# A change to a kernel

A Trainium2 kernel in raw Bass. Each change is traced through the code before it is run; then its result is given, and at the end why.

## The inputs

From the reference program:

~~~python
kernel_name = 'mk_conv_seq_d2_conv_nchw512_r2_c64233'
~~~

The reference program's inputs, by name, type and shape:

~~~text
x: float32 [8, 256, 48, 48]
L0_conv_Wk: float32 [256, 256]
L0_conv_bk: float32 [256]
L0_conv_Wq: float32 [256, 256]
L0_conv_bq: float32 [256]
L0_conv_Wv: float32 [256, 256]
L0_conv_bv: float32 [256]
L0_conv_Wp: float32 [256, 256]
L0_conv_bp: float32 [256]
L1_conv_w_qkv: float32 [768, 256]
L1_conv_w_dw: float32 [768, 1, 5, 5]
L1_conv_w_pw: float32 [96, 8, 8]
L1_conv_w_proj: float32 [256, 512]
L1_conv_bn_gamma: float32 [256]
L1_conv_bn_beta: float32 [256]
~~~

## The kernel

This version passes the check below. Parts that the changes do not touch are left out, as marked.

~~~python
from contextlib import ExitStack
import concourse.bass as bass
from concourse import mybir
from concourse.alu_op_type import AluOpType as ALU
ACT = mybir.ActivationFunctionType
F32 = mybir.dt.float32
F32R = mybir.dt.float32r
AX = mybir.AxisListType
P = 128
NIMG, C, H, W = 8, 256, 48, 48
HW = H * W
CT = C // P
CHUNK = 8 * W
NCH = HW // CHUNK
HEADS0, HD0 = 8, 32
PAIR = 2 * P
NPAIR = HW // PAIR
DIM, SCALE5 = 8, 5
NU = 6
# ... lines 20 to 22 left out
NG = 8
PY, PX = H // 2, W // 4
PLANE = PY * PX
ROW = PX + 1
PADDED = (PY + 1) * ROW
COLUMNS = (2, 3, 0, 1)
NB = 16
HB = NB // 2
KROWS = 3
OUTS = DIM * NG
WINDOW = PY * ROW
DT, AG = -(-NG * PADDED // P), HW // (2 * P)
# ... lines 35 to 42 stand in the diff
def wait_count(eng, sem, value):
    if isinstance(value, int) and value <= 0:
        return
    eng.wait_ge(sem, value)
# ... lines 47 to 50 left out
def cut(array, *shapes):
    pieces, first = [], 0
    for shape in shapes:
        size = 1
        for n in shape:
            size *= n
        names = "abc"[:len(shape)]
        pieces.append(array[:, first:first + size].rearrange(
            f"p ({' '.join(names)}) -> p {' '.join(names)}", **{k: n for k, n in zip(names, shape)}))
        first += size
    return pieces
def phase_l0(nc, dram, sem):
    with ExitStack() as ctx:
        def sb(name, shape, dtype=F32):
            return ctx.enter_context(nc.sbuf_tensor(name, shape, dtype))
        def ps(name, shape):
            return ctx.enter_context(nc.psum_tensor(name, shape, F32))
# ... lines 68 to 105 left out
        x_in, x_out = (x_in0, x_in1), (x_out0, x_out1)
        NW = 5
# ... lines 108 to 112 left out
        def piece(array, par, s):
# ... lines 114 to 119 left out
        def _(sp):
# ... lines 121 to 144 left out
        def _(pe):
# ... lines 146 to 153 left out
            def image(n, par):
# ... lines 155 to 200 left out
                def turn_queries(g):
# ... lines 202 to 206 left out
                    for t in range(2):
                        for h in range(CT):
                            src = qs[:, g, t, 4 * h:4 * h + 4, :].rearrange("p a b -> p (a b)")
# ... lines 210 to 256 left out
        def _(act):
# ... lines 258 to 265 left out
            def image(n, par, it, nxt):
# ... lines 267 to 280 left out
                for m in range(CT):
                    act.wait_ge(nmax_ready, n * CT + m + 1)
                    nc.scalar.activation(keys[:, m, :], keys[:, m, :], ACT.Exp, bias=nmax[:, m:m + 1],
                                         accum_out=ksum[:, m:m + 1]).then_inc(exp_done, 1)
# ... lines 285 to 317 left out
        def _(pool):
# ... lines 319 to 324 left out
            def image(n, par, nxt):
                for g in range(NPAIR):
                    pool.wait_ge(q_recip, n * NPAIR + g + 1)
                    qh = qs[:, g].rearrange("p t h d -> p (t h) d")
                    nc.gpsimd.tensor_tensor(qh, qh, qrc[:, g % 2].rearrange("p (h o) -> p h o", o=1).to_broadcast(
                        [P, 2 * HEADS0, HD0]), ALU.mult).then_inc(q_ready, 1)
                if nxt:
                    for s in range(PIECES):
                        low(n + 1, 1 - par, s)
# ... lines 334 to 341 left out
        def _(dve):
# ... lines 343 to 345 left out
            def image(n, par):
# ... lines 347 to 376 left out
                def add_x(g):
                    dve.wait_ge(x_filled, n * NPAIR + g + 1)
                    for m in range(CT):
                        xt = xs[:, par, m, g * PAIR:(g + 1) * PAIR]
                        last = nc.vector.scalar_tensor_tensor(out=xt, in0=kx[:, g % 2, m * PAIR:(m + 1) * PAIR],
# ... lines 382 to 420 left out
def phase_l1(nc, dram, sem, bnst, q, x1, work, early):
    with ExitStack() as ctx:
        def sb(name, shape, dtype=F32):
            return ctx.enter_context(nc.sbuf_tensor(name, shape, dtype))
        def ps(name, shape):
# ... lines 426 to 465 stand in the diff
        Y_CHUNKS = {1: (0, 1), 2: (2, 3), 3: (4, 5)}
        SPREADS = {(0, 5): range(0, 2), (0, 6): range(2, 5), (0, 7): range(5, 8),
                   **{(1, j): range(8 + 2 * j, 10 + 2 * j) for j in range(NG)}}
        spread_raw = stage.rearrange("p h j n -> p (h j n)")[:, 0:8 * P].rearrange("p (c j h) -> p c j h", c=2, j=4)
        def inner(b, plane):
            first = plane * PADDED + ROW
            return qpad[:, b, first:first + WINDOW].rearrange("p (r c) -> p r c", c=ROW)[
                :, :, (0 if plane % 4 >= 2 else 1):(PX if plane % 4 >= 2 else PX + 1)]
# ... lines 474 to 482 stand in the diff
            return (cv if k % 4 < 2 else tr)[:, k % 2]
        def shares(groups, first, last):
            return [range(groups * max(0, min(c, last) - first) // (last - first),
                          groups * max(0, min(c + 1, last) - first) // (last - first)) for c in range(NG)]
        def unit_at(i, u):
            return (i, u) if u < NU else (i + 1, u - NU)
# ... lines 489 to 496 stand in the diff
                sp.dma_start(dst[:], dram[name]).then_inc(w_in, 16)
            def replicate(i, u):
                n = NU // 2 * i + u // 2
                sp.wait_ge(pj_freed, i * (NU * NG) + (u + 1) * NG)
# ... lines 501 to 503 left out
                             ).then_inc(padded_out[u % 2], 16)
                sp.wait_ge(padded_out[u % 2], (n + 1) * 16)
                wait_count(sp, cv_filled, i * (NU * NG) + (u - 1) * NG)
# ... lines 507 to 537 stand in the diff
            def store_y(at, chunks):
                span = slice(chunks[0] * CHUNK, (chunks[-1] + 1) * CHUNK)
                sp.dma_start(image_of(dram["y"], at)[:, :, span], q[:, 2:4, span]).then_inc(y_out, 16)
            replicate(0, 0)
            replicate(0, 1)
            for i in range(NIMG):
# ... lines 544 to 552 stand in the diff
                if x is not None:
                    sp.dma_start(x, dram["x1"][n]).then_inc(loaded, 16)
        @block.tensor
        def _(pe):
            pe.wait_ge(w_first, 16 * NFIRST)
            def project(i, u, chunks=range(NG)):
                if u == 0:
                    pe.wait_ge(x_in, 16 * i + 16)
                for c in chunks:
                    g = i * (NU * NG) + u * NG + c
                    wait_count(pe, pj_freed, g - 1)
# ... lines 564 to 567 left out
                    mm.then_inc(pj_filled, 1)
            def convolve(i, u, j):
                if j == 0:
                    pe.wait_ge(rep_in[u % 2], reps_at(i, u))
                if j % 4 == 0:
                    pe.wait_ge(wc_ready, 2 * (i * NU + u) + j // 4 + 1)
                wait_count(pe, cv_freed, i * (NU * NG) + u * NG + j - 1)
                if 2 <= u <= 4 and j == 0:
                    wait_count(pe, y_freed, 2 * NCH * i - (10, 6, 2)[u - 2])
                for dy in range(KROWS):
                    for b in range(2):
                        first = (2 * j + b) * PADDED + dy * ROW
                        window = rep[:, u % 2, first:first + WINDOW].rearrange("p (r c) -> p r c", c=ROW)[:, :, 0:PX]
                        mm = nc.tensor.matmul(cv[64 * b:64 * b + 64, j % 2, :PLANE],
                                              wc[:, 2 * j + b, dy].rearrange("p c o -> p (c o)"), window,
# ... lines 583 to 595 stand in the diff
                                              start=(g == 0 and t == 0), stop=(g == last and t == tiles_of(p, g)[-1]))
                    mm.then_inc(vk_step, 1)
                for g in groups:
                    if g == 0 and source == 0:
# ... lines 600 to 616 stand in the diff
                        step(g - 1)
                    if g == last:
                        step(g)
            def turn_product(i, p):
                pe.wait_ge(vkm_ready, 4 * i + p + 1)
                if p == 1:
                    pe.wait_ge(sa_freed, 4 * i + p)
                else:
                    wait_count(pe, sb_freed, 4 * i + p)
                nc.tensor.transpose(ao[:, 0:P], vkm[:, p % 2, :], ident[:]).then_inc(sa_filled, 1)
            def project_product(i, p):
                pe.wait_ge(sa_freed, 4 * i + max(p + 1, 2))
                wait_count(pe, sb_freed, 4 * i + p)
                nc.tensor.matmul(ao[:, P:P + C], vkmT[:, p % 2, :], wproj[:, slot_of(p), :],
                                 start=True, stop=True, skip_group_check=True).then_inc(sb_filled, 1)
            def denominators(i, d):
                if d == 0:
# ... lines 634 to 641 stand in the diff
                for e in range(2):
                    for j in range(4):
# ... lines 644 to 647 left out
                mm.then_inc(den_filled, 1)
            def spread_out(i, ks):
                for k in ks:
                    c, j = k // 4, k % 4
                    d = c // 2
                    if k % 8 == 0:
                        pe.wait_ge(rhi_ready, i * NDEN + d + 1)
                        pe.wait_ge(rlo_ready, i * NDEN + d + 1)
                    if i is last_image:
                        wait_count(pe, bc_freed, 4 * NCH * i + (k - 3 if k >= 4 else 0))
                    else:
                        if k == 0:
                            pe.wait_ge(tr_freed, (i + 1) * NTR + DG)
                        wait_count(pe, bc_freed, 4 * NCH * i + (k - 1 if k >= 2 else 0))
                    nc.tensor.matmul(bc_bank(i, k)[:, :CHUNK], spread[:, c % 2, j, :], rhi[:, d % 2, :],
                                     start=True, stop=False)
                    nc.tensor.matmul(bc_bank(i, k)[:, :CHUNK], spread[:, c % 2, j, :], rlo[:, d % 2, :],
                                     start=False, stop=True).then_inc(bc_filled, 1)
# ... lines 666 to 672 stand in the diff
                        k = 2 * c + m
                        if c >= chunks[0] + 2:
                            pe.wait_ge(y_freed, 2 * NCH * i + k - 3)
# ... lines 676 to 679 left out
            def image(i, prev, nxt):
                for u in range(NU):
                    if u == 0 and not prev:
                        product(i, 0, range(DG))
# ... lines 684 to 707 stand in the diff
                        if u == 0 and prev:
                            if c == 1:
                                denominators(i - 1, 2)
                            spread_out(i - 1, SPREADS.get((u, c), ()))
                    if u in Y_CHUNKS and prev:
# ... lines 713 to 724 stand in the diff
            pe.wait_ge(spread_ready, 1)
            image(0, False, True)
# ... lines 727 to 732 stand in the diff
            denominators(last_image, 2)
            spread_out(last_image, range(8, 4 * NCH))
            output(last_image, range(NCH), None)
        @block.scalar
        def _(act):
            act.wait_ge(zeroed, 1)
            def project(i, u, chunks=range(NG)):
# ... lines 740 to 750 stand in the diff
                    act.wait_ge(pj_filled, i * (NU * NG) + u * NG + c + 1)
                    nc.scalar.copy(inner(u % 2, c), pj[:, c % 2, :PLANE].rearrange("p (r c) -> p r c", c=PX)
                                   ).then_inc(pj_freed, 1)
            def copy_queries(i, u):
                act.wait_ge(pj_freed, i * (NU * NG) + (u + 1) * NG)
                wait_count(act, y_filled, 2 * NCH * i)
                for l in range(0, NG, 2):
                    first = l * PADDED + ROW + (0 if l % 4 >= 2 else 1)
                    pair = qpad[:, u % 2, first:first + 2 * PADDED].rearrange("p (l n) -> p l n", l=2)[:, :, 0:WINDOW]
                    op = nc.scalar.activation(
                        q[:, HALVES[u], l * PLANE:(l + 2) * PLANE].rearrange("p (l r c) -> p l r c", l=2, r=PY),
                        pair.rearrange("p l (r c) -> p l r c", c=ROW)[:, :, :, 0:PX], ACT.Relu)
# ... lines 763 to 790 stand in the diff
                nc.scalar.copy(rhi[:, d % 2, :], rcp[:, (d % 2) * CHUNK:(d % 2 + 1) * CHUNK]).then_inc(rhi_ready, 1)
            def turn_product(i, p):
                act.wait_ge(sa_filled, 4 * i + p + 1)
                nc.scalar.copy(vkmT[:, p % 2, :], ao[:, 0:P]).then_inc(sa_freed, 1)
            def project_product(i, p):
                act.wait_ge(sb_filled, 4 * i + p + 1)
                if not (isinstance(i, int) and i == 0):
                    act.wait_ge(y_filled, 2 * NCH * i)
                nc.scalar.copy(mt[:, slot_of(p), :], ao[:, P:P + C]).then_inc(sb_freed, 1)
            def output(i, chunks):
                for c in chunks:
                    for m in range(CT):
                        act.wait_ge(y_filled, 2 * NCH * i + 2 * c + 2)
                        nc.scalar.copy(q[:, 2 + m, c * CHUNK:(c + 1) * CHUNK], y_bank(2 * c + m)[:, :CHUNK]
                                       ).then_inc(y_freed, 1)
            def image(i, prev, nxt):
                for u in range(NU):
                    if u == 0 and not prev:
                        product(i, 0, range(DG))
# ... lines 810 to 831 stand in the diff
                        if u == 0 and prev and c in (0, 3):
                            round_reciprocals(i - 1, c // 3)
                    if u in Y_CHUNKS and prev:
# ... lines 835 to 848 stand in the diff
            nc.scalar.copy(spread[:], spread_raw).then_inc(spread_ready, 1)
            image(0, False, True)
# ... lines 851 to 856 stand in the diff
        @block.gpsimd
        def _(pool):
            nc.gpsimd.memset(rep[:, :, NB * PADDED:], 0.0)
# ... lines 860 to 903 stand in the diff
                r = rcp[:, (d % 2) * CHUNK:(d % 2 + 1) * CHUNK]
                nc.vector.tensor_scalar(r, ao[:, 0:CHUNK], EPS_ATT, None, ALU.add).then_inc(den_freed, 1)
                dve.wait_ge(den_freed, i * NDEN + d + 1)
                nc.vector.reciprocal(r, r).then_inc(r_ready, 1)
            def normalize(i, ks):
                for k in ks:
                    c, j = k // 4, k % 4
                    dve.wait_ge(bc_filled, 4 * NCH * i + k + 1)
                    qc = q[:, j, c * CHUNK:(c + 1) * CHUNK]
                    nc.vector.tensor_tensor(qc, qc, bc_bank(i, k)[:, :CHUNK], ALU.mult).then_inc(bc_freed, 1)
            def statistics(i, chunks):
                for c in chunks:
                    for m in range(CT):
                        dve.wait_ge(y_freed, 2 * NCH * i + 2 * c + m + 1)
                        nc.vector.bn_stats(bnst_at(i, m, c), q[:, 2 + m, c * CHUNK:(c + 1) * CHUNK]).then_inc(bn_done, 1)
# ... lines 919 to 922 left out
            def image(i, prev):
                weights(i, 0)
                weights(i, 1, [0])
                if prev:
                    for d in range(NDEN):
                        reciprocals(i - 1, d)
                    normalize(i - 1, range(12))
# ... lines 930 to 939 stand in the diff
            reciprocals(last_image, 0)
            reciprocals(last_image, 1)
# ... lines 942 to 945 left out
def phase_out(nc, dram, sem, bnst, q, x1, early):
    with ExitStack() as ctx:
        def sb(name, shape):
            return ctx.enter_context(nc.sbuf_tensor(name, shape, F32))
# ... lines 950 to 961 left out
        y_third, _, load3 = early[2]
        buffers = ((q[:, 2:4, :], x1[:], load0), *early[:2], (y_third, xb[:, 0], load3), (q[:, 0:2, :], xb[:, 1], load4))
        store = (store0, store1, store2, store3, store4)
        NB = len(buffers)
# ... lines 966 to 968 left out
        def _(sp):
# ... lines 970 to 978 left out
        def _(pool):
# ... lines 980 to 985 left out
        def _(act):
# ... lines 987 to 989 left out
            for k in range(NIMG):
                y, _, loaded = buffers[k % NB]
                if k:
                    act.wait_ge(loaded, 32 * (k // NB + (1 if k % NB else 0)))
                for m in range(CT):
                    last = nc.scalar.activation(y[:, m], y[:, m], ACT.Identity, bias=sh[:, m:m + 1], scale=sc[:, m:m + 1])
                last.then_inc(scaled, 1)
        @block.vector
        def _(dve):
# ... lines 999 to 1016 left out
            for k in range(NIMG):
                y, x, _ = buffers[k % NB]
                dve.wait_ge(scaled, k + 1)
                nc.vector.tensor_tensor(y, y, x, ALU.add).then_inc(summed, 1)
def build(nc, dram):
    with ExitStack() as ctx:
        def sem(name):
            return ctx.enter_context(nc.semaphore(name))
# ... lines 1025 to 1028 left out
        work = ctx.enter_context(nc.sbuf_tensor("work", [P, 5 * CT * HW + 2 * CHUNK], F32))
# ... lines 1030 to 1032 left out
        phase_l1(nc, dram, sem, bnst, q, x1, work, early)
        phase_out(nc, dram, sem, bnst, q, x1, early)
def layouts(inputs):
# ... lines 1036 to 1047 left out
    rows = np.array([[3 * DIM * h + DIM * PARTS[u] + d for h in range(16 * HALVES[u], 16 * HALVES[u] + 16)
                      for d in range(DIM)] for u in range(NU)])
    by_dim = rows.reshape(NU, NB, DIM).transpose(0, 2, 1).reshape(NU, P)
# ... lines 1051 to 1057 stand in the diff
        for ry in range(2):
            for xi in range(4):
                for k in range(KROWS):
                    for r in range(2):
                        for xo in range(4):
# ... lines 1063 to 1069 stand in the diff
    out["mask32"] = (k[:, None] // HD0 == k[None] // HD0).astype(np.float32)
    group = np.stack([k % NB, 8 * (k % 2) + 2 * (k // 32) + k // 16 % 2])
    place = DIM * group + np.stack([k // NB, k // 2 % DIM])
# ... lines 1073 to 1077 left out
    row, half = k[:, None, None, None], NB * np.arange(2)[None, :, None, None]
    out["spread"] = ((row // 32 == j[None, None, :, None]) & (row % 32 == half + group[j // 2])).astype(np.float32)
    return {n: np.ascontiguousarray(v) for n, v in out.items()}
def kernel(**inputs):
# ... lines 1082 to 1085 left out
    arrays, dram = {}, {}
    for name, a in layouts(inputs).items():
        arrays[f"in_{name}"] = a
        dram[name] = nc.dram_tensor(f"in_{name}", a.shape, mybir.dt.from_np(a.dtype), kind="ExternalInput").ap()
# ... lines 1090 to 1096 stand in the diff
    got = r.results[0]["out_0"]
    got = got.reshape(NIMG, P, CT, 2, 4, PY, PX)[:, :, :, :, [COLUMNS.index(k) for k in range(4)]]
    return _np.ascontiguousarray(got.transpose(0, 2, 1, 5, 3, 6, 4)).reshape(NIMG, C, H, W)
~~~

## The check

Each version is built for the chip and then run in the instruction-level simulator with its race detector on. The run must end, and the outputs must be finite and agree with the reference within bounds. A version can fail by a data race, a semaphore race, a deadlock, NaN or inf, wrong values, a read of memory that it has not written, or a refusal by the build. The simulator fills memory that was never written with NaN and refuses most reads of bytes that still belong to an earlier tile.

## Change 1, to the kernel above

~~~diff
--- before.py
+++ after.py
@@ -35,8 +35,10 @@
 DG = -(-DT // 2)
 QPAD = DT * P
 PRODUCTS = ((0, 0, 0), (0, 1, 0), (2, 0, 1), (2, 1, 1))
-SEG = (0, DG, DG + AG, 2 * DG + AG)
-NTR = 2 * (DG + AG)
+SEG = (0, None, DG, 2 * DG)
+NTR = 2 * DG
+SPIN = HW // 2
+SPINS = [[lane // 16 * 16 + 2 * k + lane % 2 for lane in range(32)] for k in range(DIM)]
 def slot_of(product):
     _, source, half = PRODUCTS[product]
     return 2 * source + half
@@ -426,40 +428,42 @@
             return ctx.enter_context(nc.psum_tensor(name, shape, F32))
         wqkv = sb("wqkv", [P, CT, NU, P])
         wproj = sb("wproj", [P, 4, C])
-        pwe = sb("pwe", [P, NU, NB, DIM])
-        dwe = sb("dwe", [P, NU, NB, KROWS, NG])
+        taps = sb("taps", [P, 2, NB, DIM + KROWS * NG])
         wc = sb("wc", [P, NB, KROWS, DIM, NG])
         ident = sb("ident1", [P, P])
         mask8 = sb("mask8", [P, 2, P])
         headsel = sb("headsel", [P, 2, 2, 32])
         spread = sb("spread", [P, 2, 4, P], F32R)
-        qpad, rep, kva, stage = cut(work, (2, QPAD), (2, NB * PADDED + ROW), (2, HW), (2, HB // 2, PLANE))
+        qpad, rep, kva, stage, vkraw = cut(work, (2, QPAD), (2, NB * PADDED + ROW), (2, HW), (2, HB // 2, PLANE), (2, P + 1))
         rcp = work[:, 5 * CT * HW:5 * CT * HW + 2 * CHUNK]
         kvT = sb("kvT", [P, 2, 2, 2, P + 1])
-        vkraw = sb("vkraw", [P, 2, P + 1])
         vkm = sb("vkm", [P, 2, P])
         vkmT = sb("vkmT", [P, 2, P])
         dsel = sb("dsel", [P, 4, 2, 32])
         mt = sb("mt1", [P, 4, C])
         rhi = sb("rhi", [P, 2, CHUNK], F32R)
         rlo = sb("rlo", [P, 2, CHUNK], F32R)
+        spun = sb("spun", [P, 2, SPIN])
+        sums = sb("sums", [P, 2, DIM])
+        vkd = sb("vkd", [P, 2, DIM + 1])
         pj = ps("pj", [P, 2, 512])
         cv = ps("cv", [P, 2, 512])
         tr = ps("tr", [P, 2, 512])
         vk = ps("vk", [P, 512])
         ao = ps("ao", [P, 512])
-        (w_in, w_first, x_in, zeroed, ones_set, wc_ready, pj_filled, pj_freed, rep_in0, rep_in1,
-         padded_out0, padded_out1, cv_filled, cv_freed, lay_stored0, lay_stored1, lay_done0, lay_done1, tr_filled, tr_freed, vk_step, vk_freed,
+        (w_in, w_first, taps_in0, taps_in1, x_in, zeroed, ones_set, wc_ready, pj_filled, pj_freed, rep_in0, rep_in1,
+         padded_out0, padded_out1, cv_filled, cv_freed, lay_stored0, lay_stored1, lay_stored2, lay_stored3, lay_done0, lay_done1, lay_done2, lay_done3, spun_ready, spun_summed, vkd_ready, tr_filled, tr_freed, vk_step, vk_freed,
          vkm_ready, dsel_ready, sa_filled, sa_freed, sb_filled, sb_freed, den_filled, den_freed, r_ready,
          bc_filled, bc_freed, q_copied, rhi_ready, rlo_ready, spread_ready, y_filled, y_freed, bn_done, y_out) = (
             sem(f"l1_{n}") for n in (
-                "w_in w_first x_in zeroed ones_set wc_ready pj_filled pj_freed rep_in0 rep_in1 "
-                "padded_out0 padded_out1 cv_filled cv_freed lay_stored0 lay_stored1 lay_done0 lay_done1 tr_filled tr_freed vk_step vk_freed "
+                "w_in w_first taps_in0 taps_in1 x_in zeroed ones_set wc_ready pj_filled pj_freed rep_in0 rep_in1 "
+                "padded_out0 padded_out1 cv_filled cv_freed lay_stored0 lay_stored1 lay_stored2 lay_stored3 lay_done0 lay_done1 lay_done2 lay_done3 spun_ready spun_summed vkd_ready tr_filled tr_freed vk_step vk_freed "
                 "vkm_ready dsel_ready sa_filled sa_freed sb_filled sb_freed den_filled den_freed r_ready "
                 "bc_filled bc_freed q_copied rhi_ready rlo_ready spread_ready y_filled y_freed bn_done y_out").split())
+        taps_in = (taps_in0, taps_in1)
         rep_in, padded_out = (rep_in0, rep_in1), (padded_out0, padded_out1)
-        lay_stored, lay_done = (lay_stored0, lay_stored1), (lay_done0, lay_done1)
-        NFIRST, NW = 3, 5
+        lay_stored, lay_done = ((lay_stored0, lay_stored1), (lay_stored2, lay_stored3)), ((lay_done0, lay_done1), (lay_done2, lay_done3))
+        NFIRST, NW = 1, 5
         last_image = NIMG - 1
         NDEN = NCH // 2
         NREP, NLAY = 16, 16
@@ -474,9 +478,13 @@
         def reps_at(i, u):
             return (NU // 2 * i + u // 2 + 1) * NREP
         def laid_at(i, u):
-            return (NU * i + u + 1) * NLAY
+            return (NU // 2 * i + u // 2 + 1) * NLAY
         def tiles_of(p, g):
             return range(min(2, DT - 2 * g) if PRODUCTS[p][1] == 0 else 2)
+        def raw_slot(p):
+            return 1 if p == 2 else 0
+        def groups_of(p):
+            return DG if PRODUCTS[p][1] == 0 else AG
         def bc_bank(i, k):
             return (cv if i is last_image and k % 4 >= 2 else tr)[:, k % 2]
         def y_bank(k):
@@ -489,8 +497,9 @@
         block = ctx.enter_context(nc.Block())
         @block.sync
         def _(sp):
-            for dst, name in ((wqkv, "wqkv"), (pwe, "pwe"), (dwe, "dwe")):
-                sp.dma_start(dst[:], dram[name]).then_inc(w_first, 16)
+            sp.dma_start(wqkv[:], dram["wqkv"]).then_inc(w_first, 16)
+            for u in range(2):
+                sp.dma_start(taps[:, u], dram["taps"][u]).then_inc(taps_in[u], 16)
             sp.dma_start(x1[:], dram["x1"][0]).then_inc(x_in, 16)
             sp.dma_start(spread_raw, dram["spread"]).then_inc(w_in, 16)
             for dst, name in ((wproj, "wproj"), (ident, "ident"), (mask8, "mask8"), (headsel, "headsel")):
@@ -507,31 +516,41 @@
                 rows = dram["padded"][u % 2]
                 sp.dma_start(rep[:, u % 2, 0:NB * PADDED - 1], bass.AP(
                     rows.tensor, rows.offset, [[NB * PADDED, P // 2], [1, 2], [1, NB * PADDED - 1]])).then_inc(rep_in[u % 2], 16)
-            def lay_out(i, u):
+            def lay_store(i, u):
+                for h in range(2):
+                    sp.wait_ge(cv_freed, i * (NU * NG) + u * NG + 4 * (h + 1))
+                    wait_count(sp, lay_done[u % 2][h], laid_at(i, u - 2))
+                    sp.dma_start(dram["phases"][u % 2, 4 * h:4 * h + 4].rearrange("j p n -> p j n"), stage[:, h]
+                                 ).then_inc(lay_stored[u % 2][h], 16)
+            def lay_load(i, u):
                 part, half = PARTS[u], HALVES[u]
                 dst = kva[:, part - 1] if part else q[:, 2 + half]
-                for h in range(2):
-                    sp.wait_ge(cv_freed, i * (NU * NG) + u * NG + 4 * (h + 1))
-                    wait_count(sp, lay_done[h], laid_at(i, u - 1))
-                    sp.dma_start(dram["phases"][4 * h:4 * h + 4].rearrange("j p n -> p j n"), stage[:, h]
-                                 ).then_inc(lay_stored[h], 16)
                 if part:
-                    wait_count(sp, tr_filled, i * NTR + (SEG[2] if u >= 2 else 0))
+                    wait_count(sp, vkd_ready, 2 * i + (1 if u >= 2 else 0))
                 else:
                     wait_count(sp, y_out, 16 * len(Y_CHUNKS) * i)
                     wait_count(sp, bn_done, 2 * NCH * i)
                 for h in range(2):
-                    sp.wait_ge(lay_stored[h], laid_at(i, u))
-                    sp.dma_start(dst[h:P:2], dram["phases"][4 * h:4 * h + 4].rearrange(
-                        "j (k o) n -> (j k) (o n)", o=NG)).then_inc(lay_done[h], 16)
+                    sp.wait_ge(lay_stored[u % 2][h], laid_at(i, u))
+                    sp.dma_start(dst[h:P:2], dram["phases"][u % 2, 4 * h:4 * h + 4].rearrange(
+                        "j (k o) n -> (j k) (o n)", o=NG)).then_inc(lay_done[u % 2][h], 16)
             def image(i, nxt):
                 for u in range(NU):
-                    lay_out(i, u)
+                    if u + 2 < NU or nxt:
+                        ahead, v = unit_at(i, u + 2)
+                        sp.wait_ge(wc_ready, 2 * (i * NU + u) + 2)
+                        sp.dma_start(taps[:, v % 2], dram["taps"][v]).then_inc(taps_in[v % 2], 16)
+                    lay_store(i, u)
+                    if u not in (2, 3):
+                        lay_load(i, u)
                     if u == 3 and nxt:
                         sp.wait_ge(pj_filled, i * (NU * NG) + NU * NG)
                         sp.dma_start(x1[:], dram["x1"][i + 1]).then_inc(x_in, 16)
                     if u + 2 < NU or nxt:
                         replicate(*unit_at(i, u + 2))
+                    if u == 3:
+                        lay_load(i, 2)
+                        lay_load(i, 3)
                     if u in Y_CHUNKS and i:
                         sp.wait_ge(y_freed, 2 * NCH * (i - 1) + 2 * (Y_CHUNKS[u][-1] + 1))
                         store_y(i - 1, Y_CHUNKS[u])
@@ -544,9 +563,12 @@
                 image(i, i + 1 < NIMG)
             sp.wait_ge(y_out, 16 * len(Y_CHUNKS) * (NIMG - 1))
             sp.wait_ge(cv_filled, NIMG * NU * NG)
-            for h in range(2):
-                sp.wait_ge(lay_done[h], laid_at(NIMG - 1, NU - 1))
-            sp.wait_ge(tr_filled, NIMG * NTR)
+            for u in (NU - 2, NU - 1):
+                for h in range(2):
+                    sp.wait_ge(lay_done[u % 2][h], laid_at(NIMG - 1, u))
+            sp.wait_ge(tr_filled, NIMG * NTR + AG)
+            sp.wait_ge(vkd_ready, 2 * NIMG - 1)
+            sp.wait_ge(dsel_ready, 4 * NIMG)
             sp.wait_ge(q_copied, 2 * NIMG)
             for n, (y, x, loaded) in enumerate(early):
                 sp.dma_start(y, dram["y"][n]).then_inc(loaded, 16)
@@ -583,13 +605,13 @@
                                               start=(dy == 0), stop=(dy == KROWS - 1), skip_group_check=True)
                 mm.then_inc(cv_filled, 1)
             def product(i, p, groups):
-                u, source, half = PRODUCTS[p]
-                last = (DG if source == 0 else AG) - 1
+                u, source, _ = PRODUCTS[p]
                 base = i * NTR + SEG[p]
+                last = groups_of(p) - 1
                 def step(g):
                     pe.wait_ge(tr_freed, base + g + 1)
                     if g == 0:
-                        wait_count(pe, vk_freed, i * 4 + p)
+                        wait_count(pe, vk_freed, 2 * i + (p + 1) // 2)
                         pe.wait_ge(ones_set, 1)
                     for t in tiles_of(p, g):
                         mm = nc.tensor.matmul(vk[:, 0:P + 1], kvT[:, g % 2, 0, t, 0:P], kvT[:, g % 2, 1, t, :],
@@ -600,17 +622,15 @@
                         pe.wait_ge(pj_freed, i * (NU * NG) + (u + 2) * NG)
                     if g == 0 and source == 1:
                         for h in range(2):
-                            pe.wait_ge(lay_done[h], laid_at(i, u + 1))
+                            pe.wait_ge(lay_done[u % 2][h], laid_at(i, u))
+                            pe.wait_ge(lay_done[(u + 1) % 2][h], laid_at(i, u + 1))
                     wait_count(pe, tr_freed, base + (g - 1 if g >= 2 else 0))
-                    if g == 0 and p:
-                        wait_count(pe, y_freed, 2 * NCH * i - (8 if p < 3 else 0))
+                    if g == 0:
+                        wait_count(pe, y_freed, 2 * NCH * (i - 1) if p == 0 else 2 * NCH * i - (8 if p == 2 else 0))
                     for t in tiles_of(p, g):
                         for kv in range(2):
-                            if source == 0:
-                                first = (2 * g + t) * P
-                                src = qpad[:, kv, first:first + P]
-                            else:
-                                src = kva[:, kv, (2 * g + t) * P:(2 * g + t + 1) * P]
+                            first = (2 * g + t) * P
+                            src = (kva if source else qpad)[:, kv, first:first + P]
                             mm = nc.tensor.transpose(tr[:, g % 2, (2 * kv + t) * P:(2 * kv + t + 1) * P], src, ident[:])
                     mm.then_inc(tr_filled, 1)
                     if g >= 1:
@@ -634,8 +654,9 @@
                     pe.wait_ge(sb_freed, 4 * i + 4)
                     pe.wait_ge(dsel_ready, 4 * i + 4)
                     pe.wait_ge(cv_freed, (i + 1) * NU * NG)
-                    for h in range(2):
-                        pe.wait_ge(lay_done[h], laid_at(i, NU - 1))
+                    for u in (NU - 2, NU - 1):
+                        for h in range(2):
+                            pe.wait_ge(lay_done[u % 2][h], laid_at(i, u))
                     pe.wait_ge(q_copied, 2 * (i + 1))
                 else:
                     pe.wait_ge(den_freed, i * NDEN + d)
@@ -666,7 +687,7 @@
             def output(i, chunks, u):
                 pe.wait_ge(bc_freed, 4 * NCH * (i + 1))
                 if u is not None:
-                    pe.wait_ge(tr_freed, (i + 1) * NTR + (DG if u < 2 else SEG[3]))
+                    pe.wait_ge(tr_freed, (i + 1) * NTR + (DG if u < 2 else 2 * DG))
                     pe.wait_ge(cv_freed, (i + 1) * (NU * NG) + (u + 1) * NG)
                 for c in chunks:
                     for m in range(CT):
@@ -684,24 +705,27 @@
                     for j in range(NG):
                         convolve(i, u, j)
                         if u == 0 and prev:
+                            if j == 0:
+                                turn_product(i - 1, 3)
+                            if j == 2:
+                                project_product(i - 1, 3)
                             product(i, 0, shares(DG, 0, 8)[j])
                             if j >= 6:
                                 denominators(i - 1, j - 6)
                         if u == 1 and prev:
                             spread_out(i - 1, SPREADS[u, j])
                         if u == 2:
-                            product(i, 1, shares(AG, 0, 4)[j])
-                            product(i, 2, shares(DG, 4, 8)[j])
-                        if u == 4:
-                            if j == 0:
-                                project_product(i, 1)
+                            product(i, 2, shares(DG, 0, 8)[j])
+                        if u == 5 and i == last_image:
                             product(i, 3, shares(AG, 0, 8)[j])
-                        if u == 5 and j == 3:
-                            turn_product(i, 3)
-                    if u == 4:
-                        turn_product(i, 2)
-                    if u == 5:
-                        project_product(i, 3)
+                        if u == 4 and j == 0:
+                            turn_product(i, 1)
+                        if u == 4 and j == 2:
+                            project_product(i, 1)
+                        if u == 4 and j == 4:
+                            turn_product(i, 2)
+                        if u == 4 and j == 6:
+                            project_product(i, 2)
                     for c in range(NG):
                         if u + 2 < NU or nxt:
                             project(*unit_at(i, u + 2), [c])
@@ -713,12 +737,8 @@
                         output(i - 1, Y_CHUNKS[u], u)
                     if u == 1:
                         turn_product(i, 0)
-                    if u == 2:
-                        turn_product(i, 1)
                     if u == 3:
                         project_product(i, 0)
-                    if u == 4:
-                        project_product(i, 2)
             project(0, 0)
             project(0, 1)
             pe.wait_ge(w_in, 16 * NW)
@@ -727,6 +747,8 @@
             for i in range(1, NIMG - 1):
                 image(i, True, True)
             image(NIMG - 1, True, False)
+            turn_product(last_image, 3)
+            project_product(last_image, 3)
             denominators(last_image, 0)
             denominators(last_image, 1)
             spread_out(last_image, range(8))
@@ -740,11 +762,11 @@
                 if chunks[0] == 0 and not (isinstance(i, int) and i == 0 and u < 2):
                     act.wait_ge(rep_in[u % 2], (NU // 2 * i + u // 2) * NREP)
                     if u in (0, 1):
-                        act.wait_ge(tr_filled, i * NTR - AG)
+                        act.wait_ge(tr_filled, i * NTR)
                     if u in (2, 3):
                         act.wait_ge(tr_filled, i * NTR + DG)
                     if u in (4, 5):
-                        act.wait_ge(tr_filled, i * NTR + SEG[3])
+                        act.wait_ge(tr_filled, (i + 1) * NTR)
                     if u == 0 or u == 1:
                         wait_count(act, q_copied, 2 * (i - 1) + u + 1)
                 for c in chunks:
@@ -763,28 +785,26 @@
                 op.then_inc(q_copied, 1)
             def convolve(i, u, j):
                 if j % 4 == 0:
-                    wait_count(act, lay_stored[j // 4], laid_at(i, u - 1))
+                    wait_count(act, lay_stored[(u - 1) % 2][j // 4], laid_at(i, u - 1))
                 act.wait_ge(cv_filled, i * (NU * NG) + u * NG + j + 1)
                 nc.scalar.activation(stage[:, j // 4, j % 4], cv[:, j % 2, :PLANE], ACT.Copy if PARTS[u] == 2 else ACT.Relu
                                      ).then_inc(cv_freed, 1)
             def product(i, p, groups):
-                _, source, _ = PRODUCTS[p]
-                last = (DG if source == 0 else AG) - 1
                 base = i * NTR + SEG[p]
                 for g in groups:
                     act.wait_ge(tr_filled, base + g + 1)
                     wait_count(act, vk_step, base + (g - 1 if g >= 2 else 0))
                     bank = tr[:, g % 2, :].rearrange("p (x t c) -> p x t c", x=2, t=2)
                     n = len(tiles_of(p, g))
-                    if source == 0:
+                    if PRODUCTS[p][1] == 0:
                         nc.scalar.activation(kvT[:, g % 2, 0, 0:n, 0:P], bank[:, 0, 0:n], ACT.Relu)
                         nc.scalar.copy(kvT[:, g % 2, 1, 0:n, 0:P], bank[:, 1, 0:n]).then_inc(tr_freed, 1)
                     else:
                         nc.scalar.copy(kvT[:, g % 2, :, :, 0:P], bank).then_inc(tr_freed, 1)
-                    if g == last:
-                        act.wait_ge(vk_step, base + last + 1)
-                        wait_count(act, dsel_ready, 4 * i + p - 1)
-                        nc.scalar.copy(vkraw[:, p % 2, :], vk[:, 0:P + 1]).then_inc(vk_freed, 1)
+                    if g == groups_of(p) - 1:
+                        act.wait_ge(vk_step, base + groups_of(p))
+                        wait_count(act, dsel_ready, 4 * i + 1 if p == 3 else 4 * (i - 1) + p + 1)
+                        nc.scalar.copy(vkraw[:, raw_slot(p), :], vk[:, 0:P + 1]).then_inc(vk_freed, 1)
             def round_reciprocals(i, d):
                 act.wait_ge(r_ready, i * NDEN + d + 1)
                 wait_count(act, bc_filled, 4 * NCH * i + (8 if d == 2 else 0))
@@ -810,22 +830,25 @@
                     for j in range(NG):
                         convolve(i, u, j)
                         if u == 0 and prev:
+                            if j == 0:
+                                turn_product(i - 1, 3)
+                            if j == 2:
+                                project_product(i - 1, 3)
                             product(i, 0, shares(DG, 0, 8)[j])
                         if u == 1 and j == 0 and prev:
                             round_reciprocals(i - 1, 2)
                         if u == 2:
-                            product(i, 1, shares(AG, 0, 4)[j])
-                            product(i, 2, shares(DG, 4, 8)[j])
-                        if u == 4:
-                            if j == 0:
-                                project_product(i, 1)
+                            product(i, 2, shares(DG, 0, 8)[j])
+                        if u == 5 and i == last_image:
                             product(i, 3, shares(AG, 0, 8)[j])
-                        if u == 5 and j == 3:
-                            turn_product(i, 3)
-                    if u == 4:
-                        turn_product(i, 2)
-                    if u == 5:
-                        project_product(i, 3)
+                        if u == 4 and j == 0:
+                            turn_product(i, 1)
+                        if u == 4 and j == 2:
+                            project_product(i, 1)
+                        if u == 4 and j == 4:
+                            turn_product(i, 2)
+                        if u == 4 and j == 6:
+                            project_product(i, 2)
                     for c in range(NG):
                         if u + 2 < NU or nxt:
                             project(*unit_at(i, u + 2), [c])
@@ -835,14 +858,11 @@
                         output(i - 1, Y_CHUNKS[u])
                     if u == 1:
                         turn_product(i, 0)
-                    if u == 2:
-                        turn_product(i, 1)
                     if u == 3:
                         project_product(i, 0)
                         copy_queries(i, 4)
                     if u == 4:
                         copy_queries(i, 5)
-                        project_product(i, 2)
             project(0, 0)
             project(0, 1)
             act.wait_ge(w_in, 16 * NW)
@@ -851,6 +871,8 @@
             for i in range(1, NIMG - 1):
                 image(i, True, True)
             image(NIMG - 1, True, False)
+            turn_product(last_image, 3)
+            project_product(last_image, 3)
             for d in range(NDEN):
                 round_reciprocals(last_image, d)
             output(last_image, range(NCH))
@@ -860,44 +882,80 @@
             nc.gpsimd.memset(qpad[:], 0.0).then_inc(zeroed, 1)
             nc.gpsimd.memset(kvT[:, :, 1, :, P:P + 1], 1.0).then_inc(ones_set, 1)
             pool.wait_ge(w_in, 16 * NW)
-            def image(i):
-                for p in range(4):
-                    pool.wait_ge(vk_freed, 4 * i + p + 1)
-                    if p >= 2:
-                        pool.wait_ge(sa_filled, 4 * i + p - 1)
-                    else:
-                        wait_count(pool, sa_filled, 4 * i)
-                    nc.gpsimd.tensor_tensor(vkm[:, p % 2, :], vkraw[:, p % 2, 0:P], mask8[:, PRODUCTS[p][1]], ALU.mult).then_inc(vkm_ready, 1)
-                    wait_count(pool, den_filled, NDEN * i)
-                    nc.gpsimd.tensor_tensor(dsel[:, slot_of(p)].rearrange("p e h -> p (e h)"),
-                                            headsel[:, PRODUCTS[p][1]].rearrange("p e h -> p (e h)"),
-                                            vkraw[:, p % 2, P:P + 1].to_broadcast([P, 64]), ALU.mult
-                                            ).then_inc(dsel_ready, 1)
+            def masked(i, p):
+                source = PRODUCTS[p][1]
+                spread_in = source == 1 and not (i == last_image and p == 3)
+                if not spread_in:
+                    pool.wait_ge(vk_freed, 2 * i + (p + 1) // 2 + 1)
+                    whole, total = vkraw[:, raw_slot(p), 0:P], vkraw[:, raw_slot(p), P:P + 1]
+                else:
+                    pool.wait_ge(vkd_ready, 2 * i + p // 2 + 1)
+                    whole = vkd[:, p // 2, 0:DIM].rearrange("p (x c h) -> p x c h", x=1, h=1).to_broadcast([P, NG, DIM, 2])
+                    total = vkd[:, p // 2, DIM:DIM + 1]
+                shape = (lambda a: a.rearrange("p (x c h) -> p x c h", x=NG, c=DIM)) if spread_in else (lambda a: a)
+                wait_count(pool, sa_filled, 4 * i + p - 1)
+                nc.gpsimd.tensor_tensor(shape(vkm[:, p % 2, :]), shape(mask8[:, source]), whole, ALU.mult).then_inc(vkm_ready, 1)
+                wait_count(pool, den_filled, NDEN * i)
+                nc.gpsimd.tensor_tensor(dsel[:, slot_of(p)].rearrange("p e h -> p (e h)"),
+                                        headsel[:, source].rearrange("p e h -> p (e h)"),
+                                        total.to_broadcast([P, 64]), ALU.mult).then_inc(dsel_ready, 1)
             def attend(i):
                 for d in range(NDEN):
                     pool.wait_ge(rhi_ready, i * NDEN + d + 1)
                     wait_count(pool, bc_filled, 4 * NCH * i + (8 if d == 2 else 0))
                     nc.gpsimd.tensor_tensor(rlo[:, d % 2, :], rcp[:, (d % 2) * CHUNK:(d % 2 + 1) * CHUNK],
                                             rhi[:, d % 2, :].bitcast(F32), ALU.subtract).then_inc(rlo_ready, 1)
-            image(0)
-            for i in range(1, NIMG):
-                attend(i - 1)
-                image(i)
-            attend(NIMG - 1)
+            for i in range(NIMG):
+                if i:
+                    masked(i - 1, 3)
+                    attend(i - 1)
+                for p in range(3):
+                    masked(i, p)
+            masked(last_image, 3)
+            attend(last_image)
         @block.vector
         def _(dve):
-            dve.wait_ge(w_first, 16 * NFIRST)
             def weights(i, u, halves=range(2)):
                 for h in halves:
                     blocks = slice(HB * h, HB * h + HB)
+                    if h == 0:
+                        dve.wait_ge(taps_in[u % 2], 16 * (NU // 2 * i + u // 2 + 1))
                     wait_count(dve, cv_filled, i * (NU * NG) + (u - 1) * NG + 4 * (h + 1))
                     for dy in range(KROWS):
                         op = nc.vector.tensor_tensor(
                             wc[:, blocks, dy],
-                            pwe[:, u, blocks].rearrange("p g (c o) -> p g c o", o=1).to_broadcast([P, HB, DIM, NG]),
-                            dwe[:, u, blocks, dy].rearrange("p g (c o) -> p g c o", c=1).to_broadcast([P, HB, DIM, NG]),
+                            taps[:, u % 2, blocks, 0:DIM].rearrange("p g (c o) -> p g c o", o=1).to_broadcast([P, HB, DIM, NG]),
+                            taps[:, u % 2, blocks, DIM + dy * NG:DIM + (dy + 1) * NG].rearrange("p g (c o) -> p g c o", c=1).to_broadcast([P, HB, DIM, NG]),
                             ALU.mult)
                     op.then_inc(wc_ready, 1)
+            def spin(i, p, share):
+                first = (2 * i + p // 2) * 16
+                kc, vc = kva[:, 0], kva[:, 1]
+                if share[0] == 0:
+                    for u in (PRODUCTS[p][0], PRODUCTS[p][0] + 1):
+                        for h in range(2):
+                            dve.wait_ge(lay_done[u % 2][h], laid_at(i, u))
+                def turn(t):
+                    piece = slice(t // DIM * SPIN, (t // DIM + 1) * SPIN)
+                    wait_count(dve, spun_summed, first + t - 1)
+                    nc.vector.stream_shuffle(spun[:, t % 2], vc[:, piece], SPINS[t % DIM]).then_inc(spun_ready, 1)
+                def add(t):
+                    piece = slice(t // DIM * SPIN, (t // DIM + 1) * SPIN)
+                    out = (sums[:, 0] if t < DIM else sums[:, 1])[:, t % DIM:t % DIM + 1]
+                    dve.wait_ge(spun_ready, first + t + 1)
+                    nc.vector.scalar_tensor_tensor(out=spun[:, t % 2], in0=kc[:, piece], scalar=1.0, in1=spun[:, t % 2],
+                                                   op0=ALU.mult, op1=ALU.mult, accum_out=out).then_inc(spun_summed, 1)
+                for t in share:
+                    if t == 0:
+                        turn(0)
+                    if t + 1 < 16:
+                        turn(t + 1)
+                    add(t)
+                if share[-1] == 15:
+                    wait_count(dve, dsel_ready, 4 * (i - 1) + p + 1)
+                    nc.vector.tensor_reduce(vkd[:, p // 2, DIM:DIM + 1], kc, AX.X, ALU.add)
+                    dve.wait_ge(spun_summed, first + 16)
+                    nc.vector.tensor_tensor(vkd[:, p // 2, 0:DIM], sums[:, 0], sums[:, 1], ALU.add).then_inc(vkd_ready, 1)
             def reciprocals(i, d):
                 dve.wait_ge(den_filled, i * NDEN + d + 1)
                 wait_count(dve, rlo_ready, i * NDEN + (1 if d == 2 else 0))
@@ -930,10 +988,22 @@
                 weights(i, 1, [1])
                 if prev:
                     normalize(i - 1, range(12, 4 * NCH))
-                for u in range(2, NU):
-                    weights(i, u)
-                    if prev and u - 1 in Y_CHUNKS:
-                        statistics(i - 1, Y_CHUNKS[u - 1])
+                weights(i, 2)
+                if prev:
+                    statistics(i - 1, Y_CHUNKS[1])
+                spin(i, 1, range(0, 6))
+                weights(i, 3)
+                if prev:
+                    statistics(i - 1, Y_CHUNKS[2])
+                spin(i, 1, range(6, 16))
+                weights(i, 4)
+                if prev:
+                    statistics(i - 1, Y_CHUNKS[3])
+                if i != last_image:
+                    spin(i, 3, range(0, 8))
+                weights(i, 5)
+                if i != last_image:
+                    spin(i, 3, range(8, 16))
             image(0, False)
             for i in range(1, NIMG):
                 image(i, True)
@@ -1051,7 +1121,7 @@
     wq = a["L1_conv_w_qkv"][by_dim]
     out["wqkv"] = wq.transpose(2, 0, 1).reshape(CT, P, NU, P).transpose(1, 0, 2, 3)
     pw = a["L1_conv_w_pw"][rows[:, ::DIM] // DIM]
-    out["pwe"] = np.broadcast_to(pw.transpose(3, 0, 1, 2)[:, None], (NG, DIM, 2, NU, NB, DIM)).reshape(P, NU, NB, DIM)
+    pwe = np.broadcast_to(pw.transpose(3, 0, 1, 2)[:, None], (NG, DIM, 2, NU, NB, DIM)).reshape(P, NU, NB, DIM)
     dw = a["L1_conv_w_dw"].reshape(-1, SCALE5, SCALE5)[rows].reshape(NU, NB, DIM, SCALE5, SCALE5)
     dwe = np.zeros((2, DIM, 2, 4, NU, NB, KROWS, 2, 4), dw.dtype)
     for s in range(2):
@@ -1063,7 +1133,8 @@
                             dy, dx = 2 * k + ry - r, 4 * s + xi - COLUMNS[xo]
                             if 0 <= dy < SCALE5 and 0 <= dx < SCALE5:
                                 dwe[s, :, ry, xi, :, :, k, r, xo] = dw[:, :, :, dy, dx].transpose(2, 0, 1)
-    out["dwe"] = dwe.transpose(2, 3, 1, 0, 4, 5, 6, 7, 8).reshape(P, NU, NB, KROWS, NG)
+    dwe = dwe.transpose(2, 3, 1, 0, 4, 5, 6, 7, 8).reshape(P, NU, NB, KROWS * NG)
+    out["taps"] = np.concatenate([pwe, dwe], 3).transpose(1, 0, 2, 3)
     out["gb"] = np.stack([columns(a["L1_conv_bn_gamma"], CT), columns(a["L1_conv_bn_beta"], CT)], 1)
     k = np.arange(P)
     out["ident"] = np.eye(P, dtype=np.float32)
@@ -1090,7 +1161,7 @@
     for name in ("x1", "y"):
         dram[name] = nc.dram_tensor(f"scratch_{name}", (NIMG, P, CT, HW), F32).ap()
     dram["padded"] = nc.dram_tensor("scratch_padded", (2, NG, P, PADDED), F32).ap()
-    dram["phases"] = nc.dram_tensor("scratch_phases", (NG, P, PLANE), F32).ap()
+    dram["phases"] = nc.dram_tensor("scratch_phases", (2, NG, P, PLANE), F32).ap()
     dram["out"] = nc.dram_tensor("out_0", (NIMG, P, CT, HW), F32, kind="ExternalOutput").ap()
     build(nc, dram)
     r = _run(nc, [arrays], core_ids=[0])
~~~

### Trace

1. Hunks, in order.
 - Constants: SEG=(0,None,DG,2*DG), NTR=2*DG; SPIN and SPINS are new.
 - Allocation: `pwe` and `dwe` become the two-slot `taps`; `vkraw` moves into `work`; `spun`, `sums` and `vkd` are new; nine semaphores are added; NFIRST becomes 1.
 - Helpers: `laid_at` per unit parity; `raw_slot`, `groups_of`.
 - SP: taps loads, `lay_out` split into `lay_store` and `lay_load`, loads of units 2 and 3 delayed, end waits.
 - PE: `product` counts, `denominators` and `output` waits, new places for the turns and project products of p=1, 2, 3; `tr`, `vk` and `ao` banks.
 - ACT: matching moves, new counts on `tr_filled`, `lay_stored` and `dsel_ready`.
 - Pool: `masked` replaces `image`.
 - DVE: `weights` reads `taps`; the new `spin`.
 - Host: `taps` packed; `phases` doubled.

2. Constants. PADDED = 25*13 = 325, DT = ceil(2600/128) = 21, DG = 11, AG = 9, so NTR = 22. Product 0 fills counts 1 to 11 of an image and product 2 fills 12 to 22. Product 3 runs on PE only for image 7, with base 7*22+22 = 176, up to 185. That matches `sp.wait_ge(tr_filled, NIMG * NTR + AG)`.

3. Does `vkraw` inside `work` run into `rcp`? The cuts are 5376 + 10426 + 4608 + 2304 = 22714 columns, plus 258 gives 22972. `rcp` starts at 5*2*2304 = 23040. No overlap. The other allocations change by 1024+2304+16+18 minus 768+2304+258, which is 32 floats or 128 bytes per partition. The whole total cannot be formed, since some allocations are left out.

4. Does the spin compute the same block as the matmul? `lay_load` puts stage row k*8+o of block j' at partition 32j'+2k+h, so a lane is 32j'+16b+2c+h: block of 16 and parity name the group, c the dimension. `SPINS[k]` gives each lane the value at lane//16*16+2k+lane%2, which is dimension k of the same group. `sums` thus holds K times V for that dimension, and `vkd` broadcast as (x c h) lands at column 16x+2c+h, where the mask keeps its own group. The layout agrees. That `accum_out` of `scalar_tensor_tensor` sums along the row is assumed; the Trainium skill does not say it for this op.

5. Spin ordering. `turn(t)` waits `spun_summed` at first+t-1, so add(t-2) has finished on that slot. For t=2 with first=0 the wait is 1, meaning add(0). `add(t)` waits `spun_ready` at first+t+1. The closing sum waits first+16. This matters because the Trainium skill's VectorE page says the DRAIN does not make a same-engine read-after-write safe; here each such read has a semaphore.

6. Taps. Can slot 0 be overwritten while read? SP waits `wc_ready` at 2*(6i+u)+2, both halves of unit u, before loading unit u+2 in that parity. DVE waits 16*(3i+u//2+1): unit 2 of image 0 needs 32, the second load. Closed.

7. Layout loads. `lay_load(i,2)` waits `vkd_ready` 2i+1 and stands after `replicate(i,5)`. DVE reaches that increment with spin(i,1), which needs only loads 0 and 1. `lay_store(i,4)` needs load 2, issued at the end of SP's u=3. No cycle shows between SP and DVE here.

8. Now the moved turns on PE, with the unchanged waits:
 `pe.wait_ge(sa_freed, 4 * i + max(p + 1, 2))` in `project_product`, and in `turn_product`, `pe.wait_ge(vkm_ready, 4 * i + p + 1)` with `pe.wait_ge(sa_freed, 4 * i + p)` for p == 1. The hunks end before these definitions and resume after them, at `denominators`, so they keep their old form.
 The old order was turn 0 after u=1, turn 1 after u=2, project 0 after u=3. At project 0 the wait asks for max(1,2) = 2 frees, and turn 1 had been issued already.
 The new order removes `if u == 2: turn_product(i, 1)` and puts it at `if u == 4 and j == 0: turn_product(i, 1)`. Project 0 stays at `if u == 3: project_product(i, 0)`.

9. By hand for image 0:
 - PE, end of u=1: turn_product(0,0) waits `vkm_ready` 1, increments `sa_filled` to 1.
 - ACT, end of u=1: waits `sa_filled` 1, copies to `vkmT[:, 0]`, `sa_freed` becomes 1.
 - PE, u=2: product(0,2) and convolutions, with no transpose into `ao`.
 - PE, end of u=3: project_product(0,0) waits `sa_freed` >= 2.
 - PE, u=4, j=0: turn_product(0,1) would raise `sa_filled` to 2. It comes later in the same PE stream.

10. Can anything else raise `sa_freed` to 2? The printed increments are only in ACT's `turn_product`, which first waits `act.wait_ge(sa_filled, 4 * i + p + 1)`. `sa_filled` is incremented only by PE's `turn_product`. ACT's own call for p=1 is likewise at u=4, j=0, and ACT reaches project_product(0,0) at the end of u=3, waiting on `sb_filled` 1, which PE has not produced. Pool may finish masked(0,1), but that raises only `vkm_ready` and `dsel_ready`. The 64-deep PE queue does not help: per the Trainium skill's TensorE page only LDWEIGHTS is pulled ahead and matmuls stay in program order, and the wait sits in the instruction stream ahead of the turn. The stream holds at 1 of 2 for good.

11. Could PE be stopped earlier? Product 2 of image 0 waits `vk_freed` 2*0+(3)//2 = 1, the free of product 0, and `pj_freed` 32, both met. ACT's copy of product 2 into `vkraw` slot 1 waits `dsel_ready` 4*(0-1)+3 < 0, skipped. Projection of unit 4 waits `tr_filled` 22, reached when product 2's transposes end at u=2. So image 0 gets as far as step 9.

12. Remaining places. Products' `y_freed` counts 12i-8 for p=2 and 12(i-1) for p=0 agree with outputs at u=1 to u=3. Product 3's turn for image i-1 at u=0, j=0 waits `sb_freed` 4(i-1)+3, freed at u=4, j=6 of the image before. `vkd` slots wait `dsel_ready` 4(i-1)+p+1 before reuse. Nothing further found in those.

13. Weighing. The dependency in steps 8 to 10 holds on every schedule: PE waits for a free that only its own later transpose can bring about, in the first image. No race or bad value found comes before it; the close SBUF budget and the accumulator meaning are lesser doubts. The forecast is a hang at project_product(0,0).

Verdict before the run: it deadlocks (chance of passing: 3 in 100).

### Result

The version deadlocked.

~~~text
DeadlockException: Deadlock detected!
simulate(): machine quiescent with 26 timeline(s) still parked — deadlock:
  core 0 I-15157: parked on SemWait { wait: SyncWait { sync_type: semaphore, id: 176, ant_name: Some("l1_sb_filled"), wait_mode: sem_ge_imm, wait_value: Some(1), wait_reg: None }, receive_overhead_ns: 8 }
  core 0 I-17933: parked on SemWait { wait: SyncWait { sync_type: semaphore, id: 167, ant_name: Some("l1_vkd_ready"), wait_mode: sem_ge_imm, wait_value: Some(2), wait_reg: None }, receive_overhead_ns: 8 }
  core 0 I-18300: parked on SemWait { wait: SyncWait { sync_type: semaphore, id: 155, ant_name: Some("l1_cv_filled"), wait_mode: sem_ge_imm, wait_value: Some(36), wait_reg: None }, receive_overhead_ns: 7 }
[cut]
~~~

## Trying a fix

Steps 8 to 10 found it. `l1_sb_filled` at 1 is ACT parked in `project_product(0, 0)`; `l1_vkd_ready` at 2 (Pool) and `l1_cv_filled` at 36 (DVE) follow; the message is cut. Each project must count its own turn only; turn 1 must now await project 0's `sb_freed`.

~~~diff
--- before.py
+++ after.py
@@ -640,11 +640,8 @@
             def turn_product(i, p):
                 pe.wait_ge(vkm_ready, 4 * i + p + 1)
-                if p == 1:
-                    pe.wait_ge(sa_freed, 4 * i + p)
-                else:
-                    wait_count(pe, sb_freed, 4 * i + p)
+                wait_count(pe, sb_freed, 4 * i + p)
                 nc.tensor.transpose(ao[:, 0:P], vkm[:, p % 2, :], ident[:]).then_inc(sa_filled, 1)
             def project_product(i, p):
-                pe.wait_ge(sa_freed, 4 * i + max(p + 1, 2))
+                pe.wait_ge(sa_freed, 4 * i + p + 1)
                 wait_count(pe, sb_freed, 4 * i + p)
                 nc.tensor.matmul(ao[:, P:P + C], vkmT[:, p % 2, :], wproj[:, slot_of(p), :],
~~~

Turns and projects now alternate, so project p needs p + 1 frees of its image, and turn p needs p freed projects. ACT reads project 0 before it reaches unit 4, so the new `sb_freed` wait can be met and keeps turn 1 off bank `ao` during that read. The counts followed through later images and the tail close. What the hang may have hidden is the shuffle, `accum_out` or the undivided race check, never reached to the end. Chance of passing: 77 in 100.

The patched version passed the check.

The run confirms that the hang is gone, and the check found no race or wrong value in the patched version; that version was not run on a chip. The patch cures the fault and leaves the turns where the change put them. It rules out an overlap of turn 1 with ACT's copy of project 0 out of the same bank `ao`, which on a chip would be a bank collision. The two edits ran together, so the run alone does not show that the `sb_freed` edit was needed. The check called for no other edit.

## Why change 1 failed

The rule comes from the code: a wait must not need an increment that its own stream brings about only later. In the passing kernel turn 1 stood before project 0, so the `max` could be met, and it also kept project 0 off `ao` until ACT had copied turn 1. A chip would hang too: `sa_freed` can never reach 2.

The trace in hindsight. The forecast was right, by the real cause; steps 8 to 10 decided it. In step 7, "which needs only loads 0 and 1" holds of the layout loads but not of all waits: `spin(i,1)` also waits `dsel_ready` 4*(i-1)+2, skipped for image 0. The trace missed that turn 1's `sa_freed` 4i+1 wait, moved behind project 0, does not cover ACT's later copy of `ao[:, P:P + C]`; the patched version waits `sb_freed` 4i+1 instead. Step 4 rested on a guess about `accum_out`. The failing run could not settle it; the patched version ran to the end with outputs within bounds, which bears the guess out in the simulator.

To carry over. When a change moves a producer call later in an engine's stream, recount every unchanged wait written for the old order, here a `max(p + 1, 2)`, and check that its count can be reached without any instruction that stands later in the same stream.
